# A change to a kernel

A Trainium2 kernel in raw Bass. Each change is traced through the code before it is run; then its result is given, and at the end why.

## The inputs

The reference program's inputs, by name, type and shape:

~~~text
L0_attn_x: float32 [32, 256, 128]
L0_attn_Wq: float32 [128, 128]
L0_attn_bq: float32 [128]
L0_attn_Wk: float32 [128, 128]
L0_attn_bk: float32 [128]
L0_attn_Wv: float32 [128, 128]
L0_attn_bv: float32 [128]
L0_attn_Wo: float32 [128, 128]
L0_attn_bo: float32 [128]
L0_ffn_w_router: float32 [128, 8]
L0_ffn_w1: float32 [8, 128, 256]
L0_ffn_w3: float32 [8, 128, 256]
L0_ffn_w2: float32 [8, 256, 128]
L0_ffn_sw1: float32 [128, 256]
L0_ffn_sw3: float32 [128, 256]
L0_ffn_sw2: float32 [256, 128]
~~~

## The kernel

This version passes the check below. Parts that the changes do not touch are left out, as marked.

~~~python
from contextlib import ExitStack
import concourse.bass as bass
from concourse import mybir
F32 = mybir.dt.float32
F32R = mybir.dt.float32r
BF16 = mybir.dt.bfloat16
U32 = mybir.dt.uint32
ALU = mybir.AluOpType
ACT = mybir.ActivationFunctionType
AX = mybir.AxisListType
P = 128
BANK = 512
NJ = 4
ROWS = P // NJ
EPS = 1e-5
MASKED = -3.0e38
def program(nc, x, wq, bq, wk, bk, wv, bv, wo, bo, w_router, w1, w3, w2, sw1, sw3, sw2, out):
    B, S, D = x.shape
    E, _, HID = w1.shape
    HD = 8
    H = D // HD
    NG = H // NJ
    SEQS = 2
    T = SEQS * S
    NT = T // P
    QT = S // P
    GROUPS = B // SEQS
    NE = E + 1
    NH = HID // P
    STEPS = NE * NH
    PAIRS = NG * SEQS * NJ // 2
    UNITS = SEQS * 3
    SLOTS = 4
    SCALE = float(HD) ** -0.5
    ONE = 3 * HD
    assert D == P and T == BANK and QT == 2 and NH == 2 and GROUPS % 2 == 0 and E == 8
    x_v = x.rearrange("(g s) (t p) d -> g p (s t) d", s=SEQS, p=P)
    out_v = out.rearrange("(g s) (t p) d -> g p (s t) d", s=SEQS, p=P)
    with ExitStack() as ctx:
        def sb(name, shape, dt=F32):
# ... lines 41 to 47 stand in the diff
        wraw = sb("wraw", [P, 4, P])
        wqk = sb("wqk", [P, 2, P])
        wqkhi, wqklo = sb("wqkhi", [P, 2, P], F32R), sb("wqklo", [P, 2, P], F32R)
        wvr = sb("wvr", [P, P + E])
        woT = sb("woT", [P, P])
        bqk = sb("bqk", [P, 2])
        bv_b, bo_b = sb("bv_b", [P, P]), sb("bo_b", [P, P])
        ident, identb = sb("ident", [P, P]), sb("identb", [P, P], BF16)
        causal = sb("causal", [P, 4, P], BF16)
        onerow = sb("onerow", [P, 1])
        iota8 = sb("iota8", [P, E])
        minushalf = sb("minushalf", [P, NT])
        xin = [sb(f"xin{i}", [P, NT, D]) for i in range(2)]
# ... lines 61 to 64 left out
        xT = [sb(f"xT{i}", [P, T]) for i in range(2)]
        xThi = [sb(f"xThi{i}", [P, T], F32R) for i in range(2)]
        xTlo = [sb(f"xTlo{i}", [P, T], F32R) for i in range(2)]
        qkhi = [sb(f"qkhi{i}", [P, T], F32R) for i in range(2)]
        qklo = [sb(f"qklo{i}", [P, T], F32R) for i in range(2)]
        qst = sb("qst", [P, NG, T], F32R)
        qm = sb("qm", [P, NG, T], F32R)
        kbd = sb("kbd", [P, NG, NJ, T], F32R)
        va = [sb(f"va{i}", [P, NT, H, ROWS]) for i in range(2)]
        mx = sb("mx", [P, NG, NT, NJ])
        mcol = sb("mcol", [P, 2, NT, P])
        pt = sb("pt", [P, SLOTS, 2, 3 * P])
        oT = sb("oT", [P, NG, T])
        rec, on = sb("rec", [P, NT, H]), sb("on", [P, NT, D])
# ... lines 79 to 82 left out
        gate1, gate2 = sb("gate1", [P, NT]), sb("gate2", [P, NT])
        hot1, hot2 = sb("hot1", [P, NT, E]), sb("hot2", [P, NT, E])
        cw1, cw2, cw = sb("cw1", [P, NT, E]), sb("cw2", [P, NT, E]), sb("cw", [P, NT, E])
        act1 = [sb(f"act1_{i}", [P, T]) for i in range(2)]
# ... lines 87 to 97 stand in the diff
        waited = sem("waited")
        x_in = [sem(f"x_in{i}") for i in range(2)]
        stored = [sem(f"stored{i}") for i in range(2)]
# ... lines 101 to 107 left out
        xT_copied = sem("xT_copied")
        xT_hi = sem("xT_hi")
        xT_split = sem("xT_split")
        qk_full = sem("qk_full")
        qk_hi = sem("qk_hi")
        qk_split = sem("qk_split")
        qk_stacked = sem("qk_stacked")
# ... lines 115 to 119 left out
        qk_scores = sem("qk_scores")
        max_done = sem("max_done")
# ... lines 122 to 124 left out
        kq_scores = sem("kq_scores")
        exp_done = sem("exp_done")
# ... lines 127 to 129 left out
        oN_full = sem("oN_full")
# ... lines 131 to 134 left out
        h1_full = sem("h1_full")
        h3_full = sem("h3_full")
        silu_done = sem("silu_done")
        hid_done = sem("hid_done")
        y_full = sem("y_full")
        y_added = sem("y_added")
# ... lines 141 to 154 stand in the diff
            return M[USES.index(use) % 2]
        def freed(use, n, group):
            at = USES.index(use)
            before = [k for k in range(at % 2, at, 2) if (group if USES[k] in FINISH else n) is not None]
            if before:
                kind, k = USES[before[-1]]
                base = n if (kind, k) not in FINISH else group
            elif group is None:
                return None
            else:
                kind, k = USES[len(USES) - 2 + at % 2]
                base = group
# ... lines 167 to 169 left out
        def bank_free(pe, use, n, group):
            wait = freed(use, n, group)
            if wait:
                pe.wait_ge(*wait)
# ... lines 174 to 180 left out
        def x_count(n, par):
            return None if n is None else 8 * n + (8 if par else 16)
        block = ctx.enter_context(nc.Block())
        @block.sync
# ... lines 185 to 194 stand in the diff
                    sp.dma_start(bqk[ROWS * j:ROWS * j + ROWS, n:n + 1],
                                 b[ROWS * j:ROWS * j + ROWS].rearrange("(g d) -> d g", d=HD),
# ... lines 197 to 226 stand in the diff
                    sp.dma_start(xin[par][:], x_v[bass.ds(n + 1, 1)].rearrange("o p t d -> (o p) t d"))\
                      .then_inc(x_in[par], 16)
                sp.wait_ge(y_added, 1 + YADDS * (group + 1))
                sp.dma_start(out_v[bass.ds(group, 1)].rearrange("o p t d -> (o p) t d"), res[par][:])\
                  .then_inc(stored[par], 16)
            over_groups(sp, step)
            for s in stored:
# ... lines 234 to 255 stand in the diff
                                        bo_b[:].unsqueeze(1).broadcast_to([P, NT, D]), ALU.add).then_inc(xres_done, 1)
# ... lines 257 to 266 stand in the diff
                diag = pt[:, p % SLOTS, :, 0:2 * P]
                nc.gpsimd.affine_select(out=diag, in_=diag, compare_op=ALU.is_ge, fill=0.0, base=0,
                                        pattern=[[0, 2], [0, 2], [1, P]], channel_multiplier=-1).then_inc(p_masked, 1)
            def step(n, group, par):
# ... lines 271 to 292 stand in the diff
            def hi_of_qk(n):
                for o in range(2):
                    act.wait_ge(qk_full, 2 * n + o + 1)
                    if o == 0 and not (isinstance(n, int) and n == 0):
                        act.wait_ge(qk_stacked, STACKS * n)
                    nc.scalar.activation(qkhi[o][:], bank(("qk", o))[:], ACT.Identity,
# ... lines 299 to 329 stand in the diff
                act.wait_ge(o_full, NG * group + g + 1)
                nc.scalar.activation(oT[:, g, :], Y[g % 2][:], ACT.Copy).then_inc(o_copied, 1)
            over_groups(act, step)
        @block.vector
# ... lines 334 to 361 stand in the diff
                    nc.vector.bn_stats(stats[:, t, :], xin[par][:, t, :]).then_inc(stats_done, 1)
                dve.wait_ge(stats_done, NT * (n + 1))
                dve.sem_inc(waited)
# ... lines 365 to 367 left out
                nc.vector.tensor_scalar(vareps[:], mv[:, :, 1], EPS, None, ALU.add).then_inc(var_done, 1)
            def norm_apply(n, par):
                dve.wait_ge(rstd_done, n + 1)
                for t in range(NT):
                    nc.vector.tensor_scalar(xn[:, t, :], xin[par][:, t, :], mv[:, t, 0:1], rstd[:, t:t + 1],
                                            ALU.subtract, ALU.mult).then_inc(xn_done, 1)
# ... lines 374 to 379 stand in the diff
                                               in1=qkhi[o][:].bitcast(F32), op0=ALU.add, op1=ALU.subtract)\
                  .then_inc(qk_split, 1)
            def copy_v(n, par, k):
                dve.wait_ge(vr_full, 2 * n + k + 1)
                src = bank(("vr", k))[:, 0:2 * (P + E)].rearrange("p (t c) -> p t c", t=2)
                for t in range(2):
                    last = nc.vector.tensor_tensor(va[par][:, 2 * k + t, :, 0:HD],
                                                   src[:, t, 0:P].rearrange("p (h d) -> p h d", d=HD),
                                                   bv_b[:].rearrange("p (h d) -> p h d", d=HD), ALU.add)
                last.then_inc(v_copied, 1)
                nc.vector.tensor_copy(lg[par][:, 2 * k:2 * k + 2, :], src[:, :, P:P + E]).then_inc(lg_copied, 1)
            def route_top(group, par):
                dve.wait_ge(lg_copied, 2 * (group + 1))
                dve.sem_inc(waited)
# ... lines 394 to 402 left out
            def route_gates(group):
# ... lines 404 to 410 left out
                nc.vector.tensor_scalar(gden[:], expgap[:], 1.0, None, ALU.add).then_inc(routed, 1)
# ... lines 412 to 414 left out
                nc.vector.tensor_tensor(cw1[:], hot1[:], gate1[:].unsqueeze(2).broadcast_to([P, NT, E]),
                                        ALU.mult)
                nc.vector.tensor_tensor(gate2[:], expgap[:], gate1[:], ALU.mult).then_inc(routed, 1)
                dve.wait_ge(routed, k + 5)
                nc.vector.tensor_tensor(cw2[:], hot2[:], gate2[:].unsqueeze(2).broadcast_to([P, NT, E]),
# ... lines 420 to 435 stand in the diff
                                        ALU.mult).then_inc(m_split, 1)
                dve.wait_ge(m_split, 2 * (NG * n + g) + 1)
                nc.vector.scalar_tensor_tensor(out=cols[:, :, :, ONE + 1].bitcast(F32R), in0=mx[:, g], scalar=-1.0,
                                               in1=cols[:, :, :, ONE], op0=ALU.mult,
                                               op1=ALU.subtract).then_inc(m_split, 1)
            def add_max(n, g):
# ... lines 442 to 447 stand in the diff
                r = rec[:, t, :].rearrange("p (g j) -> p g j", j=NJ)
                nc.vector.reciprocal(r, src[:, :, :, HD]).then_inc(rec_done, 1)
                dve.wait_ge(rec_done, NT * group + t + 1)
                nc.vector.tensor_tensor(on[:, t, :].rearrange("p (j g d) -> p g j d", g=NG, d=HD), src[:, :, :, 0:HD],
                                        r.unsqueeze(3).broadcast_to([P, NG, NJ, HD]), ALU.mult).then_inc(on_done, 1)
            def hidden(group, s):
                dve.wait_ge(h3_full, STEPS * group + s + 1)
                dve.wait_ge(silu_done, STEPS * group + s + 1)
                nc.vector.tensor_tensor(hid[s // NH % 2][:, s % NH, :], act1[s % 2][:], A[s % 2][:, 1, :],
                                        ALU.mult).then_inc(hid_done, 1)
            def add_expert(group, par, e):
                dve.wait_ge(y_full, NE * group + e + 1)
                if e == 0:
                    dve.wait_ge(xres_done, group + 1)
                if e < E:
                    for t in range(NT):
# ... lines 464 to 466 left out
                        nc.vector.scalar_tensor_tensor(out=acc[:, t, :], in0=Y[e % 2][:, t * D:(t + 1) * D],
                                                       scalar=cw[:, t, e:e + 1], in1=before[:, t, :],
                                                       op0=ALU.mult, op1=ALU.add).then_inc(y_added, 1)
                else:
                    dve.wait_ge(y_added, 1 + YADDS * group + NT * E)
                    dve.wait_ge(stored[par], 16 + 8 * group - (8 if par else 0))
                    nc.vector.tensor_tensor(res[par][:], acc[:], Y[e % 2][:].rearrange("p (t d) -> p t d", d=D),
# ... lines 474 to 524 stand in the diff
            last.then_inc(wT_ready, 1)
            def three(o, hi, lo, xhi, xlo):
                nc.tensor.matmul(o, hi, xhi, start=True, stop=False)
                nc.tensor.matmul(o, hi, xlo, start=False, stop=False)
                return nc.tensor.matmul(o, lo, xhi, start=False, stop=True)
            def transpose_x(n, group):
                bank_free(pe, ("xT", 0), n, group)
                pe.wait_ge(xn_done, NT * (n + 1))
                for t in range(NT):
                    last = nc.tensor.transpose(bank(("xT", 0))[:, t * P:(t + 1) * P], xn[:, t, :], ident[:])
                last.then_inc(xT_full, 1)
            def project_qk(n, group, par):
                pe.wait_ge(xT_split, n + 1)
                for o in range(2):
                    bank_free(pe, ("qk", o), n, group)
# ... lines 540 to 545 stand in the diff
                        last = nc.tensor.matmul(bank(("vr", k))[:, t * (P + E):(t + 1) * (P + E)],
# ... lines 547 to 579 stand in the diff
            def pair_scores(group, p):
                g, b, j0 = of_pair(p)
                if p == 0:
                    pe.wait_ge(hid_done, 1 + STEPS * group)
                if p % 4 == 0:
                    pe.wait_ge(qm_done, NG * group + g + 1)
                if p >= 2:
                    pe.wait_ge(exp_done, PAIRS * group + p - 1)
                for a in range(2):
                    o = A[p % 2][:, a, 0:3 * P].rearrange("p (c q) -> p c q", q=P)
                    for kt, columns in ((1, o[:, 0:2]), (0, o[:, 0:3:2])):
                        last = nc.tensor.matmul(columns, kbd[:, g, j0 + a, b * S + kt * P:b * S + (kt + 1) * P],
                                                qm[:, g, b * S:(b + 1) * S].rearrange("p (c q) -> p c q", q=P),
                                                start=True, stop=True)
                last.then_inc(kq_scores, 1)
            def pair_output(group, par, p):
# ... lines 596 to 599 left out
                if p % 4 == 0 and g >= 2:
                    pe.wait_ge(o_copied, NG * group + g - 1)
                pe.wait_ge(p_masked, PAIRS * group + p + 1)
                for a in range(2):
                    j = j0 + a
                    o = Y[g % 2][ROWS * j:ROWS * (j + 1), b * S:(b + 1) * S]
                    h = NG * j + g
                    pr = pt[:, p % SLOTS, a, :].rearrange("p (c q) -> p c q", q=P)
                    nc.tensor.matmul(o.rearrange("p (c q) -> p c q", q=P), va[par][:, QT * b, h, :], pr[:, 0:3:2],
                                     start=True, stop=False)
                    last = nc.tensor.matmul(o[:, P:2 * P], va[par][:, QT * b + 1, h, :], pr[:, 1],
# ... lines 611 to 628 stand in the diff
                else:
                    pe.wait_ge(y_added, 1 + YADDS * group + NT * (e - 1))
                pe.wait_ge(hid_done, 1 + STEPS * group + NH * (e + 1))
                if e == NE - 1:
                    pe.wait_ge(onT_copied, group + 1)
                for t in range(NT):
                    o, c = Y[e % 2][:, t * D:(t + 1) * D], slice(t * P, (t + 1) * P)
                    for hh in range(NH):
                        last = nc.tensor.matmul(o, hid[e % 2][:, hh, c], w2s[:, e, hh, :], start=(hh == 0),
                                                stop=(hh == NH - 1 and e < NE - 1))
# ... lines 639 to 652 stand in the diff
                for t in range(NT):
                    last = nc.tensor.transpose(bank(("onT", 0))[:, t * P:(t + 1) * P], on[:, t, :], ident[:])
                last.then_inc(onT_full, 1)
# ... lines 656 to 701 stand in the diff
        "L0_attn_bo", "L0_ffn_w_router", "L0_ffn_w1", "L0_ffn_w3", "L0_ffn_w2", "L0_ffn_sw1", "L0_ffn_sw3",
        "L0_ffn_sw2"]
def kernel(**inputs):
# ... lines 705 to 718 left out
~~~

## The check

Each version is built for the chip and then run in the instruction-level simulator with its race detector on. The run must end, and the outputs must be finite and agree with the reference within bounds. A version can fail by a data race, a semaphore race, a deadlock, NaN or inf, wrong values, a read of memory that it has not written, or a refusal by the build. The simulator fills memory that was never written with NaN and refuses most reads of bytes that still belong to an earlier tile.

## Change 1, to the kernel above

~~~diff
--- before.py
+++ after.py
@@ -41,7 +41,6 @@
             return ctx.enter_context(nc.sbuf_tensor(name, shape, dt))
         def sem(name):
             return ctx.enter_context(nc.semaphore(name))
-        w13 = sb("w13", [P, NE, HID])
         w1hi, w1lo = sb("w1hi", [P, NE, HID], F32R), sb("w1lo", [P, NE, HID], F32R)
         w3hi, w3lo = sb("w3hi", [P, NE, HID], F32R), sb("w3lo", [P, NE, HID], F32R)
         w2s = sb("w2s", [P, NE, NH, D])
@@ -87,11 +86,14 @@
         hid = [sb(f"hid{i}", [P, NH, T]) for i in range(2)]
         acc = sb("acc", [P, NT, D])
         res = [sb(f"res{i}", [P, NT, D]) for i in range(2)]
+        w1raw = pt[:].rearrange("p s a c -> p (s a c)")[:, 0:NE * HID].rearrange("p (e h) -> p e h", h=HID)
+        w3raw = w2s[:].rearrange("p e a d -> p e (a d)")
         A = [ctx.enter_context(nc.psum_tensor(f"A{i}", [P, 2, BANK], F32)) for i in range(2)]
         Y = [ctx.enter_context(nc.psum_tensor(f"Y{i}", [P, BANK], F32)) for i in range(2)]
         M = [ctx.enter_context(nc.psum_tensor(f"M{i}", [P, BANK], F32)) for i in range(2)]
         d_watt, d_wexp, d_w2, d_bias = sem("d_watt"), sem("d_wexp"), sem("d_w2"), sem("d_bias")
-        c_pool, c_dve, c_ones = sem("c_pool"), sem("c_dve"), sem("c_ones")
+        c_ident, c_small, c_kzero = sem("c_ident"), sem("c_small"), sem("c_kzero")
+        c_va, c_zero, c_onerow, c_ones = sem("c_va"), sem("c_zero"), sem("c_onerow"), sem("c_ones")
         wT_ready, wT_copied = sem("wT_ready"), sem("wT_copied")
         wqk_hi, wqk_split = sem("wqk_hi"), sem("wqk_split")
         wexp_hi, wexp_split = sem("wexp_hi"), sem("wexp_split")
@@ -141,14 +143,18 @@
         STACKS = 16 * 2 * NJ * 3
         ROUTE = 2 * NT + 9
         YADDS = E * NT + 1
-        FIRST = 3
-        USES = [("xT", 0), ("qk", 0), ("qk", 1), ("vr", 0), ("vr", 1)]
+        PER_SLOT = 2
+        X_AT, V_AT, QK_AT = 2, 4, 7
+        FIRST = 4
+        SLOTS_G = UNITS // PER_SLOT
+        USES = [("xT", 0), ("vr", 0), ("vr", 1), ("qk", 0), ("qk", 1)]
         USES += [("oN", t) for t in range(NT)] + [("onT", 0)]
         FINISH = set(USES[5:])
-        for g in range(NG + 1):
+        for slot in range(NG * SLOTS_G + 1):
+            g, k = divmod(slot, SLOTS_G)
             if g < NG:
-                USES += [("scores", UNITS * g + k) for k in range(UNITS)]
-            if g > 0:
+                USES += [("scores", PER_SLOT * slot + u) for u in range(PER_SLOT)]
+            if g > 0 and k == 0:
                 USES += [("mT", g - 1)]
         assert len(USES) % 2 == 0
         def bank(use):
@@ -185,10 +191,9 @@
         def _(sp):
             for s in stored:
                 sp.sem_inc(s, 16)
+            sp.dma_start(xin[0][:], x_v[0]).then_inc(x_in[0], 16)
             for n, w in enumerate((wq, wk, wv, wo)):
                 sp.dma_start(wraw[:, n, :], w).then_inc(d_watt, 16)
-            sp.dma_start(xin[0][:], x_v[0]).then_inc(x_in[0], 16)
-            sp.dma_start(xin[1][:], x_v[1]).then_inc(x_in[1], 16)
             sp.dma_start(wvr[:, P:P + E], w_router).then_inc(d_watt, 16)
             for n, b in enumerate((bq, bk)):
                 for j in range(NJ):
@@ -197,30 +202,40 @@
                                  allow_slow_non_contiguous=True).then_inc(d_bias, 16)
             for b, t in ((bv, bv_b), (bo, bo_b)):
                 sp.dma_start(t[:], b.partition_broadcast(P)).then_inc(d_bias, 16)
-            sp.dma_start(w13[:, 0:E, :], w1.rearrange("e d h -> d e h")).then_inc(d_wexp, 16)
-            sp.dma_start(w13[:, E, :], sw1).then_inc(d_wexp, 16)
-            for e in range(E):
-                sp.dma_start(w2s[:, e], w2[e].rearrange("(a p) d -> p a d", p=P)).then_inc(d_w2, 16)
-            sp.dma_start(w2s[:, E], sw2.rearrange("(a p) d -> p a d", p=P)).then_inc(d_w2, 16)
-            def stack(n):
-                for o, (dst, parts) in enumerate(((qst, (qkhi, qkhi, qklo)), (kbd, (qkhi, qklo, qkhi)))):
-                    sp.wait_ge(qk_split, 2 * n + o + 1)
-                    for j in range(NJ):
-                        for r in range(3):
-                            at = ROWS * j + HD * r
-                            to = dst[at:at + HD] if o == 0 else dst[at:at + HD, :, j, :]
-                            sp.dma_start(to.bitcast(F32), parts[r][o][ROWS * j:ROWS * j + ROWS, :].bitcast(F32)).then_inc(qk_stacked, 16)
+            for raw, w, sw in ((w1raw, w1, sw1), (w3raw, w3, sw3)):
+                sp.dma_start(raw[:, 0:E, :], w.rearrange("e d h -> d e h")).then_inc(d_wexp, 16)
+                sp.dma_start(raw[:, E, :], sw).then_inc(d_wexp, 16)
+            sp.dma_start(xin[1][:], x_v[1]).then_inc(x_in[1], 16)
+            def stack(o, dst, parts):
+                for j in range(NJ):
+                    for r in range(3):
+                        at = ROWS * j + HD * r
+                        to = dst[at:at + HD] if o == 0 else dst[at:at + HD, :, j, :]
+                        sp.dma_start(to.bitcast(F32), parts[r][o][ROWS * j:ROWS * j + ROWS, :].bitcast(F32))\
+                          .then_inc(qk_stacked, 16)
+            def stack_q(n):
+                sp.wait_ge(qk_split, 2 * n + 1)
+                stack(0, qst, (qkhi, qkhi, qklo))
+            def stack_k(n, group):
+                sp.wait_ge(qk_split, 2 * n + 2)
+                if group is None:
+                    sp.wait_ge(c_ones, NJ)
+                else:
+                    sp.wait_ge(kq_scores, PAIRS * (group + 1))
+                stack(1, kbd, (qkhi, qklo, qkhi))
             def step(n, group, par):
                 if group is None:
-                    sp.wait_ge(c_ones, NJ)
-                    stack(n)
-                    sp.wait_ge(wexp_split, 1)
-                    sp.dma_start(w13[:, 0:E, :], w3.rearrange("e d h -> d e h")).then_inc(d_wexp, 16)
-                    sp.dma_start(w13[:, E, :], sw3).then_inc(d_wexp, 16)
+                    sp.wait_ge(c_zero, 1)
+                    stack_q(n)
+                    stack_k(n, group)
+                    sp.wait_ge(wexp_split, 2)
+                    for e in range(E):
+                        sp.dma_start(w2s[:, e], w2[e].rearrange("(a p) d -> p a d", p=P)).then_inc(d_w2, 16)
+                    sp.dma_start(w2s[:, E], sw2.rearrange("(a p) d -> p a d", p=P)).then_inc(d_w2, 16)
                     return
                 if n is not None:
-                    sp.wait_ge(kq_scores, PAIRS * (group + 1))
-                    stack(n)
+                    stack_q(n)
+                    stack_k(n, group)
                 if n is not None and not (isinstance(n, int) and n == GROUPS - 1):
                     sp.wait_ge(xn_done, NT * (group + 1))
                     sp.wait_ge(xres_done, group + 1)
@@ -234,22 +249,20 @@
                 sp.wait_ge(s, 16 + 16 * GROUPS // 2)
         @block.gpsimd
         def _(pool):
-            nc.gpsimd.memset(ident[:], 0.0).then_inc(c_pool, 1)
-            nc.gpsimd.memset(identb[:], 0.0).then_inc(c_pool, 1)
-            nc.gpsimd.memset(causal[:], 0.0).then_inc(c_pool, 1)
-            pool.wait_ge(c_pool, 3)
-            for m in (ident, identb):
-                nc.gpsimd.affine_select(out=m[:], in_=m[:], compare_op=ALU.not_equal, fill=1.0, base=0,
-                                        pattern=[[-1, P]], channel_multiplier=1).then_inc(c_pool, 1)
+            nc.gpsimd.memset(ident[:], 0.0).then_inc(c_ident, 1)
+            nc.gpsimd.memset(identb[:], 0.0).then_inc(c_small, 1)
+            nc.gpsimd.memset(causal[:], 0.0).then_inc(c_small, 1)
+            pool.wait_ge(c_ident, 1)
+            nc.gpsimd.affine_select(out=ident[:], in_=ident[:], compare_op=ALU.not_equal, fill=1.0, base=0,
+                                    pattern=[[-1, P]], channel_multiplier=1).then_inc(c_ident, 1)
+            nc.gpsimd.memset(minushalf[:], -0.5).then_inc(c_small, 1)
+            pool.wait_ge(c_small, 3)
+            nc.gpsimd.affine_select(out=identb[:], in_=identb[:], compare_op=ALU.not_equal, fill=1.0, base=0,
+                                    pattern=[[-1, P]], channel_multiplier=1).then_inc(c_small, 1)
             nc.gpsimd.affine_select(out=causal[:], in_=causal[:], compare_op=ALU.is_ge, fill=MASKED, base=0,
-                                    pattern=[[0, 4], [-1, P]], channel_multiplier=1).then_inc(c_pool, 1)
+                                    pattern=[[0, 4], [-1, P]], channel_multiplier=1).then_inc(c_small, 1)
             nc.gpsimd.iota(iota8[:], pattern=[[1, E]], base=0, channel_multiplier=0,
-                           allow_small_or_imprecise_dtypes=True).then_inc(c_pool, 1)
-            nc.gpsimd.memset(minushalf[:], -0.5).then_inc(c_pool, 1)
-            nc.gpsimd.memset(qst[:].bitcast(F32), 0.0).then_inc(c_pool, 1)
-            nc.gpsimd.memset(kbd[:].bitcast(F32), 0.0).then_inc(c_pool, 1)
-            nc.gpsimd.memset(mcol[:], 0.0).then_inc(c_pool, 1)
-            pool.wait_ge(d_bias, 16 * (2 * NJ + 2))
+                           allow_small_or_imprecise_dtypes=True).then_inc(c_small, 1)
             def xres_of(n, par, count):
                 pool.wait_ge(x_in[par], count)
                 nc.gpsimd.tensor_tensor(xres[par][:], xin[par][:],
@@ -257,10 +270,6 @@
             def inverse_deviation(n):
                 pool.wait_ge(var_done, n + 1)
                 nc.gpsimd.tensor_tensor(rstd[:], vareps[:], minushalf[:], ALU.pow).then_inc(rstd_done, 1)
-            def split_x(n, par):
-                pool.wait_ge(xT_hi, n + 1)
-                nc.gpsimd.tensor_tensor(xTlo[par][:], xT[par][:], xThi[par][:].bitcast(F32),
-                                        ALU.subtract).then_inc(xT_split, 1)
             def mask(group, p):
                 pool.wait_ge(exp_done, PAIRS * group + p + 1)
                 pool.sem_inc(waited)
@@ -271,22 +280,19 @@
                 count = x_count(n, 1 - par)
                 if group is None:
                     inverse_deviation(n)
+                    nc.gpsimd.memset(kbd[:].bitcast(F32), 0.0).then_inc(c_kzero, 1)
+                    pool.wait_ge(d_bias, 16 * (2 * NJ + 2))
                     xres_of(n, 1 - par, count)
-                    split_x(n, 1 - par)
                     return
                 for p in range(PAIRS):
                     if p == 0 and n is not None:
                         inverse_deviation(n)
                     mask(group, p)
-                    if p == 5 and n is not None:
-                        xres_of(n, 1 - par, count)
-                    if p == 6 and n is not None:
-                        split_x(n, 1 - par)
+                if n is not None:
+                    xres_of(n, 1 - par, count)
             over_groups(pool, step)
         @block.scalar
         def _(act):
-            act.wait_ge(wT_copied, 2)
-            nc.scalar.activation(wqkhi[:], wqk[:], ACT.Copy).then_inc(wqk_hi, 1)
             def split_x(n, par):
                 act.wait_ge(xT_copied, n + 1)
                 nc.scalar.activation(xThi[par][:], bank(("xT", 0))[:], ACT.Copy).then_inc(xT_hi, 1)
@@ -299,31 +305,34 @@
                                          bias=bqk[:, o:o + 1]).then_inc(qk_hi, 1)
             def step(n, group, par):
                 if group is None:
+                    act.wait_ge(wT_copied, 2)
+                    nc.scalar.activation(wqkhi[:], wqk[:], ACT.Copy).then_inc(wqk_hi, 1)
+                    split_x(n, 1 - par)
                     act.wait_ge(d_bias, 16 * (2 * NJ + 2))
-                    split_x(n, 1 - par)
                     hi_of_qk(n)
-                    for k, hi in enumerate((w1hi, w3hi)):
+                    for k, (hi, raw) in enumerate(((w1hi, w1raw), (w3hi, w3raw))):
                         act.wait_ge(d_wexp, 32 * (k + 1))
-                        nc.scalar.activation(hi[:], w13[:], ACT.Copy).then_inc(wexp_hi, 1)
+                        nc.scalar.activation(hi[:], raw, ACT.Copy).then_inc(wexp_hi, 1)
                     return
                 for p in range(PAIRS):
                     act.wait_ge(kq_scores, PAIRS * group + p + 1)
                     nc.scalar.activation(pt[:, p % SLOTS], A[p % 2][:, :, 0:3 * P], ACT.Exp, scale=SCALE)\
                       .then_inc(exp_done, 1)
-                    if p == 2:
+                    if p == 1:
                         act.wait_ge(routed, ROUTE * group + 2 * NT + 2)
                         nc.scalar.activation(expgap[:], gap[:], ACT.Exp).then_inc(gap_exp, 1)
-                    if p == 5 and n is not None:
+                    if p == X_AT and n is not None:
                         split_x(n, 1 - par)
-                    if p == 9 and n is not None:
+                    if p == QK_AT + 1 and n is not None:
                         hi_of_qk(n)
                     if p % 4 == 2 and p > 4:
                         copy_o(act, group, p // 4 - 1)
-                copy_o(act, group, NG - 1)
                 for s in range(STEPS):
                     act.wait_ge(h1_full, STEPS * group + s + 1)
                     nc.scalar.activation(act1[s % 2][:], A[s % 2][:, 0, :], ACT.Silu).then_inc(silu_done, 1)
-                    if s == 3:
+                    if s == 0:
+                        copy_o(act, group, NG - 1)
+                    if s == 2:
                         act.wait_ge(onT_full, group + 1)
                         nc.scalar.activation(onT[:], bank(("onT", 0))[:], ACT.Copy).then_inc(onT_copied, 1)
             def copy_o(act, group, g):
@@ -334,28 +343,32 @@
         def _(dve):
             dve.sem_inc(hid_done)
             dve.sem_inc(y_added)
-            for i in range(2):
-                nc.vector.memset(va[i][:], 0.0).then_inc(c_dve, 1)
-            dve.wait_ge(c_dve, 2)
-            for i in range(2):
-                nc.vector.memset(va[i][:, :, :, HD:HD + 1], 1.0).then_inc(c_dve, 1)
-            dve.wait_ge(c_pool, 11)
-            nc.vector.tensor_reduce(onerow[:], ident[:].rearrange("p (j r) -> p j r", r=ROWS)[:, :, ONE:ONE + 2],
-                                    AX.XY, ALU.add).then_inc(c_dve, 1)
-            dve.wait_ge(wT_ready, 1)
-            for o in range(2):
-                nc.vector.tensor_copy(wqk[:, o, :].rearrange("p (j d g) -> p j g d", j=NJ, d=HD),
-                                      A[0][:, 0, o * P:(o + 1) * P].rearrange("p (j g d) -> p j g d", j=NJ, d=HD))\
-                  .then_inc(wT_copied, 1)
-            nc.vector.tensor_copy(wvr[:, 0:P], A[0][:, 0, 2 * P:3 * P]).then_inc(wT_copied, 1)
-            nc.vector.tensor_copy(woT[:], A[0][:, 0, 3 * P:4 * P]).then_inc(wT_copied, 1)
-            dve.wait_ge(wqk_hi, 1)
-            nc.vector.tensor_tensor(wqklo[:], wqk[:], wqkhi[:].bitcast(F32), ALU.subtract).then_inc(wqk_split, 1)
-            dve.wait_ge(c_dve, 5)
-            for j in range(NJ):
-                rows = slice(ROWS * j, ROWS * (j + 1))
-                nc.vector.tensor_scalar(kbd[rows, :, j, :], kbd[rows, :, j, :].bitcast(F32), onerow[rows, 0:1], None,
-                                        ALU.add).then_inc(c_ones, 1)
+            def attention_weights():
+                dve.wait_ge(wT_ready, 1)
+                for o in range(2):
+                    nc.vector.tensor_copy(wqk[:, o, :].rearrange("p (j d g) -> p j g d", j=NJ, d=HD),
+                                          A[0][:, 0, o * P:(o + 1) * P].rearrange("p (j g d) -> p j g d", j=NJ, d=HD))\
+                      .then_inc(wT_copied, 1)
+                nc.vector.tensor_copy(wvr[:, 0:P], A[0][:, 0, 2 * P:3 * P]).then_inc(wT_copied, 1)
+                nc.vector.tensor_copy(woT[:], A[0][:, 0, 3 * P:4 * P]).then_inc(wT_copied, 1)
+                dve.wait_ge(wqk_hi, 1)
+                nc.vector.tensor_tensor(wqklo[:], wqk[:], wqkhi[:].bitcast(F32), ALU.subtract).then_inc(wqk_split, 1)
+            def value_padding():
+                for i in range(2):
+                    nc.vector.memset(va[i][:], 0.0).then_inc(c_va, 1)
+                dve.wait_ge(c_va, 2)
+                for i in range(2):
+                    nc.vector.memset(va[i][:, :, :, HD:HD + 1], 1.0).then_inc(c_va, 1)
+            def ones_of_k():
+                dve.wait_ge(c_ident, 2)
+                nc.vector.tensor_reduce(onerow[:], ident[:].rearrange("p (j r) -> p j r", r=ROWS)[:, :, ONE:ONE + 2],
+                                        AX.XY, ALU.add).then_inc(c_onerow, 1)
+                dve.wait_ge(c_onerow, 1)
+                dve.wait_ge(c_kzero, 1)
+                for j in range(NJ):
+                    rows = slice(ROWS * j, ROWS * (j + 1))
+                    nc.vector.tensor_scalar(kbd[rows, :, j, :], kbd[rows, :, j, :].bitcast(F32), onerow[rows, 0:1],
+                                            None, ALU.add).then_inc(c_ones, 1)
             def norm_stats(n, par, count):
                 dve.wait_ge(x_in[par], count)
                 for t in range(NT):
@@ -374,6 +387,10 @@
             def copy_x(n, par):
                 dve.wait_ge(xT_full, n + 1)
                 nc.vector.tensor_copy(xT[par][:], bank(("xT", 0))[:]).then_inc(xT_copied, 1)
+            def lo_of_x(n, par):
+                dve.wait_ge(xT_hi, n + 1)
+                nc.vector.tensor_tensor(xTlo[par][:], xT[par][:], xThi[par][:].bitcast(F32),
+                                        ALU.subtract).then_inc(xT_split, 1)
             def lo_of_qk(n, o):
                 dve.wait_ge(qk_hi, 2 * n + o + 1)
                 nc.vector.scalar_tensor_tensor(out=qklo[o][:], in0=bank(("qk", o))[:], scalar=bqk[:, o:o + 1],
@@ -420,16 +437,17 @@
                                         ALU.mult).then_inc(routed, 1)
                 dve.wait_ge(routed, k + 6)
                 nc.vector.tensor_tensor(cw[:], cw1[:], cw2[:], ALU.add).then_inc(routed, 1)
-            def maxima(n, g):
-                for k in range(UNITS):
-                    b, u = divmod(k, 3)
-                    src = bank(("scores", UNITS * g + k))
-                    dve.wait_ge(qk_scores, UNITS * (NG * n + g) + k + 1)
-                    if u == 0:
-                        o, i = mx[:, g, QT * b, :], src[:].rearrange("p (j k) -> p j k", j=NJ)
-                    else:
-                        o, i = mx[:, g, QT * b + 1, 2 * u - 2:2 * u], src[:].rearrange("p (j k) -> p j k", j=2)
-                    nc.vector.reduce_max(o, i, AX.X).then_inc(max_done, 1)
+            def row_maxima(n, k):
+                b, u = divmod(k % UNITS, 3)
+                g = k // UNITS
+                src = bank(("scores", k))
+                dve.wait_ge(qk_scores, UNITS * NG * n + k + 1)
+                if u == 0:
+                    o, i = mx[:, g, QT * b, :], src[:].rearrange("p (j k) -> p j k", j=NJ)
+                else:
+                    o, i = mx[:, g, QT * b + 1, 2 * u - 2:2 * u], src[:].rearrange("p (j k) -> p j k", j=2)
+                nc.vector.reduce_max(o, i, AX.X).then_inc(max_done, 1)
+            def split_max(n, g):
                 cols = mcol[:, g % 2].rearrange("p t (j r) -> p t j r", r=ROWS)
                 dve.wait_ge(max_done, UNITS * (NG * n + g + 1))
                 nc.vector.tensor_scalar(cols[:, :, :, ONE].bitcast(F32R), mx[:, g], -1.0, None,
@@ -442,6 +460,15 @@
                 dve.wait_ge(mT_full, NG * n + g + 1)
                 nc.vector.tensor_tensor(qm[:, g, :], qst[:, g, :].bitcast(F32), bank(("mT", g))[:],
                                         ALU.add).then_inc(qm_done, 1)
+            def maxima(n, slot):
+                g, k = divmod(slot, SLOTS_G)
+                if g < NG:
+                    for u in range(PER_SLOT):
+                        row_maxima(n, PER_SLOT * slot + u)
+                    if k == SLOTS_G - 1:
+                        split_max(n, g)
+                if g > 0 and k == 0:
+                    add_max(n, g - 1)
             def normalise(group, t):
                 src = bank(("oN", t))[:].rearrange("p (g j r) -> p g j r", g=NG, r=ROWS)
                 dve.wait_ge(oN_full, NT * group + t + 1)
@@ -474,51 +501,54 @@
                                             ALU.add).then_inc(y_added, 1)
             def step(n, group, par):
                 count = x_count(n, 1 - par)
+                if group is None:
+                    value_padding()
                 if n is not None:
                     norm_stats(n, 1 - par, count)
-                if group is not None:
+                if group is None:
+                    for z in (qst[:].bitcast(F32), mcol[:]):
+                        nc.vector.memset(z, 0.0).then_inc(c_zero, 1)
+                else:
                     route_top(group, par)
                 if n is not None:
                     norm_apply(n, 1 - par)
-                if group is not None:
+                if group is None:
+                    attention_weights()
+                else:
                     route_gates(group)
                 if n is not None:
+                    copy_x(n, 1 - par)
+                    lo_of_x(n, 1 - par)
                     if group is None:
                         dve.wait_ge(d_bias, 16 * (2 * NJ + 2))
-                    copy_x(n, 1 - par)
+                    copy_v(n, 1 - par, 0)
+                    copy_v(n, 1 - par, 1)
                     lo_of_qk(n, 0)
                     lo_of_qk(n, 1)
-                    copy_v(n, 1 - par, 0)
-                    copy_v(n, 1 - par, 1)
-                if group is None:
-                    for g in range(NG):
-                        maxima(n, g)
-                        if g > 0:
-                            add_max(n, g - 1)
-                    add_max(n, NG - 1)
-                    for k, (hi, lo) in enumerate(((w1hi, w1lo), (w3hi, w3lo))):
+                if group is None:
+                    ones_of_k()
+                    for k, (lo, raw, hi) in enumerate(((w1lo, w1raw, w1hi), (w3lo, w3raw, w3hi))):
                         dve.wait_ge(wexp_hi, k + 1)
-                        nc.vector.tensor_tensor(lo[:], w13[:], hi[:].bitcast(F32), ALU.subtract).then_inc(wexp_split, 1)
+                        nc.vector.tensor_tensor(lo[:], raw, hi[:].bitcast(F32), ALU.subtract).then_inc(wexp_split, 1)
+                    for slot in range(NG * SLOTS_G + 1):
+                        maxima(n, slot)
                     return
                 for e in range(NE):
-                    hidden(group, NH * e)
-                    hidden(group, NH * e + 1)
+                    for hh in range(NH):
+                        s = NH * e + hh
+                        hidden(group, s)
+                        if e == 0:
+                            for t in range(hh * NT // NH, (hh + 1) * NT // NH):
+                                normalise(group, t)
+                        if n is not None and 0 <= s - FIRST <= NG * SLOTS_G:
+                            maxima(n, s - FIRST)
                     if e > 0:
                         add_expert(group, par, e - 1)
-                    if e == 0:
-                        for t in range(NT):
-                            normalise(group, t)
-                    if n is not None and FIRST <= e <= FIRST + NG:
-                        g = e - FIRST
-                        if g < NG:
-                            maxima(n, g)
-                        if g > 0:
-                            add_max(n, g - 1)
                 add_expert(group, par, NE - 1)
             over_groups(dve, step)
         @block.tensor
         def _(pe):
-            pe.wait_ge(c_pool, 11)
+            pe.wait_ge(c_ident, 2)
             pe.wait_ge(d_watt, 16 * 5)
             for k in range(4):
                 last = nc.tensor.transpose(A[0][:, 0, k * P:(k + 1) * P], wraw[:, k, :], ident[:])
@@ -540,6 +570,7 @@
                     three(bank(("qk", o))[:], wqkhi[:, o, :], wqklo[:, o, :], xThi[par][:], xTlo[par][:])\
                         .then_inc(qk_full, 1)
             def project_v(n, group, par):
+                pe.wait_ge(xT_copied, n + 1)
                 for k in range(2):
                     bank_free(pe, ("vr", k), n, group)
                     for t in range(2):
@@ -547,33 +578,39 @@
                                                 xT[par][:, (2 * k + t) * P:(2 * k + t + 1) * P], wvr[:],
                                                 start=True, stop=True)
                     last.then_inc(vr_full, 1)
-            def scores(n, group, g):
-                if g == 0:
+            def scores(n, group, k):
+                g = k // UNITS
+                b, u = divmod(k % UNITS, 3)
+                if k == 0:
                     pe.wait_ge(qk_stacked, STACKS * (n + 1))
-                for k in range(UNITS):
-                    b, u = divmod(k, 3)
-                    use = ("scores", UNITS * g + k)
-                    o = bank(use)
-                    bank_free(pe, use, n, group)
-                    at = b * S + (P if u else 0)
-                    q = qst[:, g, at:at + P]
-                    if u == 0:
-                        nc.tensor.matmul(o[:].rearrange("p (j k) -> p j k", j=NJ), q, kbd[:, g, :, at:at + P],
-                                         start=True, stop=False)
-                        last = nc.tensor.matmul(o[:].rearrange("p (j k) -> p j k", j=NJ), identb[:], causal[:],
-                                                start=False, stop=True)
-                    else:
-                        nc.tensor.matmul(o[:].rearrange("p (j k) -> p j k", j=2), q,
-                                         kbd[:, g, 2 * u - 2:2 * u, b * S:(b + 1) * S], start=True, stop=False)
-                        last = nc.tensor.matmul(o[:].rearrange("p (j k) -> p j k", j=2)[:, :, P:2 * P], identb[:],
-                                                causal[:, 0:2, :], start=False, stop=True)
-                    last.then_inc(qk_scores, 1)
+                o = bank(("scores", k))
+                bank_free(pe, ("scores", k), n, group)
+                at = b * S + (P if u else 0)
+                q = qst[:, g, at:at + P]
+                if u == 0:
+                    nc.tensor.matmul(o[:].rearrange("p (j k) -> p j k", j=NJ), q, kbd[:, g, :, at:at + P],
+                                     start=True, stop=False)
+                    last = nc.tensor.matmul(o[:].rearrange("p (j k) -> p j k", j=NJ), identb[:], causal[:],
+                                            start=False, stop=True)
+                else:
+                    nc.tensor.matmul(o[:].rearrange("p (j k) -> p j k", j=2), q,
+                                     kbd[:, g, 2 * u - 2:2 * u, b * S:(b + 1) * S], start=True, stop=False)
+                    last = nc.tensor.matmul(o[:].rearrange("p (j k) -> p j k", j=2)[:, :, P:2 * P], identb[:],
+                                            causal[:, 0:2, :], start=False, stop=True)
+                last.then_inc(qk_scores, 1)
             def transpose_max(n, group, g):
                 bank_free(pe, ("mT", g), n, group)
                 pe.wait_ge(m_split, 2 * (NG * n + g + 1))
                 for t in range(NT):
                     last = nc.tensor.transpose(bank(("mT", g))[:, t * P:(t + 1) * P], mcol[:, g % 2, t, :], ident[:])
                 last.then_inc(mT_full, 1)
+            def prepare_maxima(n, group, slot):
+                g, k = divmod(slot, SLOTS_G)
+                if g < NG:
+                    for u in range(PER_SLOT):
+                        scores(n, group, PER_SLOT * slot + u)
+                if g > 0 and k == 0:
+                    transpose_max(n, group, g - 1)
             def of_pair(p):
                 g, r = divmod(p, SEQS * 2)
                 return g, r // 2, (r % 2) * 2
@@ -611,18 +648,17 @@
                                             start=False, stop=True)
                 if p % 4 == 3:
                     last.then_inc(o_full, 1)
-            def up(group, par, e):
-                for hh in range(NH):
-                    s = NH * e + hh
-                    if s < 2:
-                        pe.wait_ge(exp_done, PAIRS * (group + 1) - 1 + s)
-                    else:
-                        pe.wait_ge(hid_done, STEPS * group + s)
-                    c = slice(hh * P, (hh + 1) * P)
-                    three(A[s % 2][:, 0, :], w1hi[:, e, c], w1lo[:, e, c], xThi[par][:], xTlo[par][:])\
-                        .then_inc(h1_full, 1)
-                    three(A[s % 2][:, 1, :], w3hi[:, e, c], w3lo[:, e, c], xThi[par][:], xTlo[par][:])\
-                        .then_inc(h3_full, 1)
+            def up(group, par, s):
+                e, hh = divmod(s, NH)
+                if s < 2:
+                    pe.wait_ge(exp_done, PAIRS * (group + 1) - 1 + s)
+                else:
+                    pe.wait_ge(hid_done, STEPS * group + s)
+                c = slice(hh * P, (hh + 1) * P)
+                three(A[s % 2][:, 0, :], w1hi[:, e, c], w1lo[:, e, c], xThi[par][:], xTlo[par][:])\
+                    .then_inc(h1_full, 1)
+                three(A[s % 2][:, 1, :], w3hi[:, e, c], w3lo[:, e, c], xThi[par][:], xTlo[par][:])\
+                    .then_inc(h3_full, 1)
             def down(group, e):
                 if e < 2:
                     pe.wait_ge(o_copied, NG * (group + 1) - 1 + e)
@@ -639,14 +675,14 @@
                     if e == NE - 1:
                         last = nc.tensor.matmul(o, onT[:, c], woT[:], start=False, stop=True)
                 last.then_inc(y_full, 1)
-            def attention_rows(n, group):
-                for t in range(NT):
-                    bank_free(pe, ("oN", t), n, group)
+            def attention_rows(n, group, t):
+                bank_free(pe, ("oN", t), n, group)
+                if t == 0:
                     pe.wait_ge(o_copied, NG * (group + 1))
-                    for g in range(NG):
-                        last = nc.tensor.transpose(bank(("oN", t))[:, g * P:(g + 1) * P], oT[:, g, t * P:(t + 1) * P],
-                                                   ident[:])
-                    last.then_inc(oN_full, 1)
+                for g in range(NG):
+                    last = nc.tensor.transpose(bank(("oN", t))[:, g * P:(g + 1) * P], oT[:, g, t * P:(t + 1) * P],
+                                               ident[:])
+                last.then_inc(oN_full, 1)
             def attention_columns(n, group):
                 bank_free(pe, ("onT", 0), n, group)
                 pe.wait_ge(on_done, NT * (group + 1))
@@ -656,46 +692,48 @@
             def step(n, group, par):
                 if group is None:
                     transpose_x(n, group)
+                    pe.wait_ge(wT_copied, 4)
+                    project_v(n, group, 1 - par)
                     pe.wait_ge(wqk_split, 1)
                     project_qk(n, group, 1 - par)
-                    pe.wait_ge(wT_copied, 4)
-                    project_v(n, group, 1 - par)
-                    for g in range(NG):
-                        scores(n, group, g)
-                        if g > 0:
-                            transpose_max(n, group, g - 1)
-                    transpose_max(n, group, NG - 1)
+                    pe.wait_ge(c_small, 6)
+                    for slot in range(NG * SLOTS_G + 1):
+                        if slot == SLOTS_G:
+                            pe.wait_ge(c_zero, 2)
+                        prepare_maxima(n, group, slot)
                     pe.wait_ge(wexp_split, 2)
                     pe.wait_ge(d_w2, 16 * NE)
-                    pe.wait_ge(c_dve, 4)
+                    pe.wait_ge(c_va, 4)
                     return
                 lag = 3
                 for p in range(PAIRS + lag):
                     if p < PAIRS:
                         pair_scores(group, p)
                     if n is not None:
-                        if p == 4:
+                        if p == X_AT:
                             transpose_x(n, group)
-                        if p == 8:
+                        if p == V_AT:
+                            project_v(n, group, 1 - par)
+                        if p == QK_AT:
                             project_qk(n, group, 1 - par)
-                        if p == 10:
-                            project_v(n, group, 1 - par)
+                    if p == PAIRS + lag - 2:
+                        up(group, par, 0)
                     if p >= lag:
                         pair_output(group, par, p - lag)
                 for e in range(NE):
-                    up(group, par, e)
+                    for hh in range(NH):
+                        s = NH * e + hh
+                        if s > 0:
+                            up(group, par, s)
+                        if e == 0:
+                            for t in range(hh * NT // NH, (hh + 1) * NT // NH):
+                                attention_rows(n, group, t)
+                        if s == 2:
+                            attention_columns(n, group)
+                        if n is not None and 0 <= s - FIRST <= NG * SLOTS_G:
+                            prepare_maxima(n, group, s - FIRST)
                     if e > 0:
                         down(group, e - 1)
-                    if e == 0:
-                        attention_rows(n, group)
-                    if e == 1:
-                        attention_columns(n, group)
-                    if n is not None and FIRST <= e <= FIRST + NG:
-                        g = e - FIRST
-                        if g < NG:
-                            scores(n, group, g)
-                        if g > 0:
-                            transpose_max(n, group, g - 1)
                 down(group, NE - 1)
             over_groups(pe, step)
 _INS = ["L0_attn_x", "L0_attn_Wq", "L0_attn_bq", "L0_attn_Wk", "L0_attn_bk", "L0_attn_Wv", "L0_attn_bv", "L0_attn_Wo",
~~~

### Trace

1. Hunks in order.
   - `w13` is gone. `w1raw` becomes a view of `pt` and `w3raw` a view of `w2s`.
   - `c_pool`/`c_dve` split into `c_ident`, `c_small`, `c_kzero`, `c_va`, `c_zero`, `c_onerow`, `c_ones`.
   - `USES` is reordered (vr before qk), with scores in slots of two and `FIRST = 4`; this touches banks M0/M1.
   - SP: the w1 and w3 loads are issued together on `d_wexp`. `stack` is split into q and k, and the w2 load waits for `wexp_split` 2.
   - Pool: constants reordered, `split_x` removed, `xres_of` moved.
   - ACT: reads `w1raw`/`w3raw`; `copy_o` and the onT copy move.
   - DVE: prologue reordered, `lo_of_x` and the zeroing of `qst`/`mcol` added, maxima by slot.
   - PE: prologue reordered, `up` per step, rows and maxima per slot.

2. Sizes of the views. `pt` holds 4*2*384 = 3072 fp32 per partition and `w1raw` takes 9*256 = 2304. `w2s` holds 9*2*128 = 2304, exactly the size of `w3raw`. Shapes fit and `w13` frees space.

3. Are the later owners of these bytes kept out? `pt` is first written by the Exp after `kq_scores`. PE reaches the first pair only after `pe.wait_ge(wexp_split, 2)`, and each split follows `dve.wait_ge(wexp_hi, k + 1)`, so both readers of `w1raw` are finished. The w2 DMAs into `w2s` follow `sp.wait_ge(wexp_split, 2)`. Both reuses close.

4. Are the raw weights present when first read? SP now issues w1[0:E], sw1, w3[0:E], sw3 back to back, each `.then_inc(d_wexp, 16)`, with no wait between. The total is 64. ACT runs `act.wait_ge(d_wexp, 32 * (k + 1))`: for k = 0 the threshold is 32, then `w1raw` is read. The old code issued the w3 pair only after `sp.wait_ge(wexp_split, 1)`, so 32 could be made only of w1's increments. That wait is removed from between the pairs.

5. Possible make-up of 32 now. Each DMA contributes 16 parts as its engines finish. The Trainium skill's DMA page states that completion is not FIFO per issuing engine, and that two in-flight DMAs sharing one semaphore can let an intermediate threshold pass before the earlier one has landed. For instance 15 from w1, 15 from sw1 and 2 from w3 make 32 while w1 bytes are missing. sw3 is small beside the w1 load, so its 16 could also come in early. No SP wait, and none on ACT, orders the w3 and sw3 increments after the w1 ones. Before this point ACT waits on `wT_copied`, `xT_copied`, `d_bias` and qk semaphores; none says anything of w1 landing. For k = 1 the threshold 64 is the full total and is sound.

6. Do neighbouring semaphores share this trouble? `d_watt` is waited at 80, the sum of five DMAs. `d_bias` is waited at 16*10, all ten. `d_w2` is waited at 16*9, all nine. `x_in` is one semaphore per parity. `qk_stacked` is waited at 384*(n+1), all 24 DMAs of q and k together, and the next stacks follow `qk_split`, which follows ACT's wait for `qk_stacked`. Only `d_wexp` at 32 is partial.

7. Pool constants. `c_small` gets identb, causal, minushalf = 3, then waits 3; two selects and iota bring 6. PE waits 6 before scores. `c_ident` reaches 2 before PE's transposes and `onerow`. `inverse_deviation` reads `minushalf` after the wait for 3. `iota8` is needed by DVE in routing, after prologue maxima that wait on scores issued behind PE's `c_small` wait. Closed.

8. `kbd` and `qst`. `kbd` memset gives `c_kzero` 1; DVE waits for it and `c_onerow`, adds ones, `c_ones` 4, and SP waits NJ = 4 before stacking k. `qst` zero gives `c_zero` 1, awaited by SP before `stack_q`. `mcol` gives 2, awaited by PE at slot 3, before the first `transpose_max`. Closed by those waits.

9. Could the prologue deadlock? PE: weight transposes (need `c_ident`, `d_watt`), then `transpose_x` waits `xn_done`. DVE reaches `norm_apply` before `attention_weights`, and Pool's rstd needs only `var_done`. ACT then waits `wT_copied` 2, produces `wqk_hi`, then `xT_hi`; DVE's `lo_of_x` follows. PE's v projection waits only `xT_copied` and `wT_copied` 4. DVE `ones_of_k` needs no stack. `wexp_hi` precedes maxima on DVE and depends on no scores. No cycle.

10. Bank sequence. `USES` has 5 + 4 + 1 + 24 + 4 = 38 entries, even. There are 3 slots per g and 13 in all, at s = 4..16, within 18 steps. PE order xT, vr0, vr1, qk0, qk1 at p = 2, 4, 7 matches DVE's `copy_x`, `copy_v`, `lo_of_qk`. oN rows 0,1 come at s = 0 and 2,3 at s = 1, with `normalise` in the same split; onT is at s = 2 on both PE and ACT. The body of `freed` is partly left out.

11. Tail of the pairs. `up(…, 0)` at p = 17 waits `exp_done` 15, the exp of pair 14, the last user of A[0]. ACT's silu 0 then precedes the last `copy_o`, whose `o_full` comes from PE at p = 18, not blocked on ACT beyond masks. Step 0 rows wait `o_copied`, which ACT can supply. Middle s = 8: `up` waits `hid_done` STEPS*group+8, which is the initial 1 plus hidden 0 through 6, so A[0] of step 6 is free. Last s = 17 is alike. Closed.

12. Weighing. The remaining changes close on printed waits. The partial wait `d_wexp` >= 32 with four DMAs in flight stands on every schedule: w3's increments can meet a wait meant for w1's. Its consequence is an unordered read of `w1raw`, but the root and the first thing a detector should name is the wait that different increments can meet. The forecast is a semaphore race, with a data-race report on `pt` as the nearest alternative.

Verdict before the run: it fails with a semaphore race (chance of passing: 6 in 100).

### Result

The version failed with a semaphore race.

~~~text
SemaphoreRace: Activation (I-600) waits for semaphore $101 d_wexp >= 32, which can be met by SP (I-70) (incremented it to 16), SP (I-71) (incremented it to 32) and also by SP (I-72) (incremented it to 48), SP (I-73) (incremented it to 64): on hardware the wait may pass after either.
~~~

## Trying a fix

Step 5 found this fault. In the message, I-600 is the wait for 32 at k = 0; I-70 and I-71 load `w1raw`, I-72 and I-73 load `w3raw`. Each pair needs its own semaphore, which cures the partial count and keeps all four loads in flight together.

~~~diff
--- before.py
+++ after.py
@@ -92,5 +92,6 @@
         Y = [ctx.enter_context(nc.psum_tensor(f"Y{i}", [P, BANK], F32)) for i in range(2)]
         M = [ctx.enter_context(nc.psum_tensor(f"M{i}", [P, BANK], F32)) for i in range(2)]
-        d_watt, d_wexp, d_w2, d_bias = sem("d_watt"), sem("d_wexp"), sem("d_w2"), sem("d_bias")
+        d_watt, d_w2, d_bias = sem("d_watt"), sem("d_w2"), sem("d_bias")
+        d_wexp = [sem(f"d_wexp{i}") for i in range(2)]
         c_ident, c_small, c_kzero = sem("c_ident"), sem("c_small"), sem("c_kzero")
         c_va, c_zero, c_onerow, c_ones = sem("c_va"), sem("c_zero"), sem("c_onerow"), sem("c_ones")
@@ -203,7 +204,7 @@
             for b, t in ((bv, bv_b), (bo, bo_b)):
                 sp.dma_start(t[:], b.partition_broadcast(P)).then_inc(d_bias, 16)
-            for raw, w, sw in ((w1raw, w1, sw1), (w3raw, w3, sw3)):
-                sp.dma_start(raw[:, 0:E, :], w.rearrange("e d h -> d e h")).then_inc(d_wexp, 16)
-                sp.dma_start(raw[:, E, :], sw).then_inc(d_wexp, 16)
+            for s, raw, w, sw in ((d_wexp[0], w1raw, w1, sw1), (d_wexp[1], w3raw, w3, sw3)):
+                sp.dma_start(raw[:, 0:E, :], w.rearrange("e d h -> d e h")).then_inc(s, 16)
+                sp.dma_start(raw[:, E, :], sw).then_inc(s, 16)
             sp.dma_start(xin[1][:], x_v[1]).then_inc(x_in[1], 16)
             def stack(o, dst, parts):
@@ -312,5 +313,5 @@
                     hi_of_qk(n)
                     for k, (hi, raw) in enumerate(((w1hi, w1raw), (w3hi, w3raw))):
-                        act.wait_ge(d_wexp, 32 * (k + 1))
+                        act.wait_ge(d_wexp[k], 32)
                         nc.scalar.activation(hi[:], raw, ACT.Copy).then_inc(wexp_hi, 1)
                     return
~~~

Each of the two waits for 32 now needs the full total of its own semaphore, made of exactly the two DMAs whose bytes are read next, so no other increment can meet it. The patch adds one semaphore and no memory. The remaining risk is a second fault elsewhere in this wide change, such as the earlier `stack_q` or a bank wait in a left-out line; the printed waits appear to close those. Chance of passing: 83 in 100.

The patched version passed the check.

The pass confirms that two waits, each for the full 32 of its own semaphore, cure the fault; the patched version was not run on a chip. It adds no order between the loads: all four still go out back to back, the overlap that the change wanted. A second semaphore is not the only cure: one wait for the full 64 before the first read would also close the race, though the w1 copy would then wait for w3 as well. The forecast's remark on bank waits in left-out lines stays a guess, which the pass bears out in the simulator only.

## Why change 1 failed

A count made by several DMAs in flight says which bytes have landed only at its full total. The message shows the breach: increments of I-72 and I-73 can meet the wait meant for I-70 and I-71. The Trainium skill's DMA page gives the reason: engines finish independently and completion is not FIFO. The old kernel used the same thresholds, but `sp.wait_ge(wexp_split, 1)` held back the w3 loads until DVE had split w1, after ACT's first wait.

On a chip, ACT could form `w1hi` from stale bytes of `pt`; the skill page reports such stale reads on trn2.

The trace in hindsight. The forecast was right. Steps 4 and 5 decided it and hold.

Step 9 is false where it says that the v projection "waits only `xT_copied` and `wT_copied` 4". `project_v` also calls `bank_free(pe, ("vr", k), n, group)`. For vr 1, at index 2 of `USES`, the earlier user of the bank is xT at index 0, so a third wait may follow; the lines choosing its semaphore are left out.

Step 1 is false where it lists `c_ones` among the semaphores made from `c_pool` and `c_dve`: the old kernel already had `c_ones`. Step 10 leans on the partly omitted `freed`. The patched version's pass supports its bank order in the simulator only.

To carry over. When a change gives a second batch of DMAs its own buffer and drops the wait that held it back, check every partial threshold on a semaphore that both batches increment: it is sound only if every increment of the later batch is ordered after that wait, or after all the increments that the wait counts.
